# A change to a kernel

A Trainium2 kernel in Tile for eight cores. Each change is traced through the code before it is run; then its result is given, and at the end why.

## The reference

~~~python
import numpy as np
import jax
import jax.numpy as jnp
def _softmax(x, axis=-1):
    return jax.nn.softmax(x, axis=axis)
def _gelu(x):
    return jax.nn.gelu(x, approximate=True)
def _silu(x):
    return jax.nn.silu(x)
def _sigmoid(x):
    return jax.nn.sigmoid(x)
def _layernorm(x, axis=-1, eps=1e-05):
    m = jnp.mean(x, axis=axis, keepdims=True)
    v = jnp.var(x, axis=axis, keepdims=True)
    return (x - m) / jnp.sqrt(v + eps)
def _scatter_add(tgt, idx, src, axis=0):
    return tgt.at[idx].add(src)
def _segment_sum(src, seg, n):
    return jax.ops.segment_sum(src, seg, n)
kernel_name = 'mk_xattn_seq_d1_seqx_r2_543892'
def setup_float32(seed: int=0):
    np.random.seed(seed)
    _w = jnp.asarray
    def _rec_inputs():
        import jax
        import jax.numpy as jnp
        _rk = jax.random.key(0)
        x = -0.0001548 + 1 * jax.random.normal(jax.random.fold_in(_rk, 1), (2, 1024, 640), jnp.float32)
        _lenS = 1024 - jax.random.randint(jax.random.fold_in(_rk, 7), (2,), 0, max(1, 1024 // 4) + 1, jnp.int32)
        _lenS2 = 2048 - jax.random.randint(jax.random.fold_in(_rk, 8), (2,), 0, max(1, 2048 // 4) + 1, jnp.int32)
        _ctx_768P = jax.random.normal(jax.random.fold_in(_rk, 11), (2, 16, 384), jnp.float32)
        _ctx_768c = jax.random.dirichlet(jax.random.fold_in(_rk, 511), 0.3 * jnp.ones((16,), jnp.float32), (2, 2048))
        _ctx_768t = jnp.einsum('bsk,bkd->bsd', _ctx_768c, _ctx_768P)
        _ctx_768t = _ctx_768t * jax.lax.rsqrt(jnp.mean(jnp.square(_ctx_768t)) + 1e-12) * 0.953939
        ctx_768 = 0.00141353 + 0.998943 * (_ctx_768t + 0.3 * jax.random.normal(jax.random.fold_in(_rk, 611), (2, 2048, 384), jnp.float32))
        return (x, ctx_768)
    x, ctx_768 = _rec_inputs()
    def _L0_xattn_setup():
        import jax, jax.numpy as jnp
        import numpy as np
        HEADS = 8
        NUM_TOKENS = 4
        CROSS_ATTENTION_DIM = 384
        def _mha(q, k, v, heads=HEADS):
            B, Sq, H = q.shape
            Sk = k.shape[1]
            d = H // heads
            qh = q.reshape(B, Sq, heads, d).transpose(0, 2, 1, 3)
            kh = k.reshape(B, Sk, heads, d).transpose(0, 2, 1, 3)
            vh = v.reshape(B, Sk, heads, d).transpose(0, 2, 1, 3)
            scores = jnp.einsum('bhqd,bhkd->bhqk', qh, kh) * jnp.asarray(d, q.dtype) ** (-0.5)
            probs = jax.nn.softmax(scores, axis=-1)
            out = jnp.einsum('bhqk,bhkd->bhqd', probs, vh)
            return out.transpose(0, 2, 1, 3).reshape(B, Sq, H)
        key = jax.random.key(0)
        ks = jax.random.split(key, 10)
        B, S, H, CAD, T = (4, 512, 640, CROSS_ATTENTION_DIM, NUM_TOKENS)
        sc = 0.02
        return {'hidden_states': jax.random.normal(ks[0], (B, S, H), jnp.float32), 'encoder_hidden_states': jax.random.normal(ks[1], (B, 77 + T, CAD), jnp.float32), 'Wq': jax.random.normal(ks[2], (H, H), jnp.float32) * sc, 'Wk': jax.random.normal(ks[3], (CAD, H), jnp.float32) * sc, 'Wv': jax.random.normal(ks[4], (CAD, H), jnp.float32) * sc, 'Wq_ca': jax.random.normal(ks[5], (T, H), jnp.float32) * sc, 'Wk_ca': jax.random.normal(ks[6], (CAD, H), jnp.float32) * sc, 'Wv_ca': jax.random.normal(ks[7], (CAD, H), jnp.float32) * sc, 'Wout': jax.random.normal(ks[8], (H, H), jnp.float32) * sc, 'b_out': jnp.zeros((H,), jnp.float32)}
    _L0_xattn_all = _L0_xattn_setup()
    _L0_xattn_in = {k: v for k, v in _L0_xattn_all.items() if k in ('Wq', 'Wk', 'Wv', 'Wq_ca', 'Wk_ca', 'Wv_ca', 'Wout', 'b_out')}
    del _L0_xattn_all
    return {'x': x, 'ctx_768': ctx_768, 'L0_xattn_Wq': _L0_xattn_in['Wq'], 'L0_xattn_Wk': _L0_xattn_in['Wk'], 'L0_xattn_Wv': _L0_xattn_in['Wv'], 'L0_xattn_Wq_ca': _L0_xattn_in['Wq_ca'], 'L0_xattn_Wk_ca': _L0_xattn_in['Wk_ca'], 'L0_xattn_Wv_ca': _L0_xattn_in['Wv_ca'], 'L0_xattn_Wout': _L0_xattn_in['Wout'], 'L0_xattn_b_out': _L0_xattn_in['b_out']}
def reference_float32(x, ctx_768, L0_xattn_Wq, L0_xattn_Wk, L0_xattn_Wv, L0_xattn_Wq_ca, L0_xattn_Wk_ca, L0_xattn_Wv_ca, L0_xattn_Wout, L0_xattn_b_out):
    import jax
    import jax.numpy as jnp
    def _L0_xattn_ref(hidden_states, encoder_hidden_states, Wq, Wk, Wv, Wq_ca, Wk_ca, Wv_ca, Wout, b_out):
        import jax, jax.numpy as jnp
        import numpy as np
        HEADS = 8
        NUM_TOKENS = 4
        CROSS_ATTENTION_DIM = 384
        def _mha(q, k, v, heads=HEADS):
            B, Sq, H = q.shape
            Sk = k.shape[1]
            d = H // heads
            qh = q.reshape(B, Sq, heads, d).transpose(0, 2, 1, 3)
            kh = k.reshape(B, Sk, heads, d).transpose(0, 2, 1, 3)
            vh = v.reshape(B, Sk, heads, d).transpose(0, 2, 1, 3)
            scores = jnp.einsum('bhqd,bhkd->bhqk', qh, kh) * jnp.asarray(d, q.dtype) ** (-0.5)
            probs = jax.nn.softmax(scores, axis=-1)
            out = jnp.einsum('bhqk,bhkd->bhqd', probs, vh)
            return out.transpose(0, 2, 1, 3).reshape(B, Sq, H)
        residual = hidden_states
        unet_size = residual.shape[1]
        end_pos = encoder_hidden_states.shape[1] - NUM_TOKENS
        enc = encoder_hidden_states[:, :end_pos, :]
        ca = encoder_hidden_states[:, end_pos:, :]
        query = hidden_states @ Wq
        keyt = enc @ Wk
        valt = enc @ Wv
        hs = _mha(query, keyt, valt)
        ca_q1 = jnp.einsum('btc,th->bch', ca, Wq_ca)
        indices = np.linspace(0, CROSS_ATTENTION_DIM - 1, unet_size).astype(np.int64)
        ca_q1 = ca_q1[:, indices, :]
        ca_hs1 = _mha(ca_q1, residual, residual)
        ca_q2 = ca_hs1 @ Wq
        ca_k2 = ca @ Wk_ca
        ca_v2 = ca @ Wv_ca
        ca_hs2 = _mha(ca_q2, ca_k2, ca_v2)
        out = hs + ca_hs2
        out = out @ Wout + b_out
        out = out + residual
        return out
    x = _L0_xattn_ref(x, ctx_768, L0_xattn_Wq, L0_xattn_Wk, L0_xattn_Wv, L0_xattn_Wq_ca, L0_xattn_Wk_ca, L0_xattn_Wv_ca, L0_xattn_Wout, L0_xattn_b_out)
    return x
_drawn_inputs = setup_float32
def setup_float32(seed=0):
    import zlib
    import numpy as np
    out = dict(_drawn_inputs(seed))
    spreads = {'L0_xattn_b_out': (0.0, 0.1)}
    factors = {'L0_xattn_Wq': 8.0, 'L0_xattn_Wk': 8.0, 'L0_xattn_Wq_ca': 8.0, 'L0_xattn_Wk_ca': 8.0}
    for name, (base, spread) in spreads.items():
        noise = np.random.default_rng([zlib.crc32(name.encode()), seed]).standard_normal(out[name].shape)
        drawn = base * np.exp(spread * noise) if base else spread * noise
        out[name] = jnp.asarray(drawn.astype(out[name].dtype))
    for name, factor in factors.items():
        out[name] = (out[name] * factor).astype(out[name].dtype)
    return out
def setup_inputs():
    return {k: jnp.asarray(v).astype(jnp.bfloat16) for k, v in setup_float32(0).items()}
def reference(**inputs):
    out = reference_float32(**{k: v.astype(jnp.float32) for k, v in inputs.items()})
    return jax.tree.map(lambda v: v.astype(jnp.bfloat16), out)
~~~

## The kernel

This version passes the check below.

~~~python
from contextlib import ExitStack
import ml_dtypes
import numpy as np
from concourse import bass, mybir
from concourse.libnrt import (
    PhysicalAddress,
    get_dma_mask_from_physical,
    logical_to_physical_core_id,
)
BF = mybir.dt.bfloat16
F32 = mybir.dt.float32
I32 = mybir.dt.int32
AF = mybir.ActivationFunctionType
ALU = mybir.AluOpType
AX = mybir.AxisListType
POOL = mybir.EngineType.Pool
SP = mybir.EngineType.SP
SHIFT = 84.0
U = 99
NK = 2044
ISC = 80.0 ** -0.5
def input_shard_spec():
    return {
        "x": ("core_a", None, None),
        "ctx_768": ("core_a", None, None),
        "L0_xattn_Wk": (None, ("core_b", "hbm")),
        "L0_xattn_Wv": (None, ("core_b", "hbm")),
        "L0_xattn_Wq": (None, ("core_b", "hbm")),
        "L0_xattn_Wk_ca": (None, ("core_b", "hbm")),
        "L0_xattn_Wv_ca": (None, ("core_b", "hbm")),
    }
def _consts():
    hd = np.arange(640)
    m = (hd[:, None] // 80 == np.arange(8)[None, :]).astype(np.float32)
    mask_hd = m.reshape(5, 128, 8).transpose(1, 0, 2).reshape(128, 40)
    p = np.arange(128)
    mask_g = ((p[:, None] % 32) // 4 == np.arange(8)[None, :]).astype(np.float32)
    rep = np.zeros((128, 128), np.float32)
    rep[:4] = p[None, :] % 4 == np.arange(4)[:, None]
    ident = np.eye(128, dtype=np.float32)
    mask_k = np.stack([p < 80, p >= 80, p < 0, p >= 96], axis=1).astype(np.float32)
    cst = np.concatenate([ident, rep, mask_hd, mask_g, mask_k], axis=1).astype(ml_dtypes.bfloat16)
    idx = np.linspace(0, 383, 1024).astype(np.int64)
    e = np.zeros((4, U, 256), np.float32)
    for j in range(4):
        for r in range(256):
            e[j, idx[256 * j + r] - 95 * j, r] = 1.0
    return cst, e.astype(ml_dtypes.bfloat16)
def _peer(arm, rank):
    chip = arm.logical - arm.logical % 8
    phys = logical_to_physical_core_id(chip + rank, arm.node_id_4)
    pa = PhysicalAddress.from_phys(phys, node_id=arm.node_id_4)
    mask = get_dma_mask_from_physical(int(arm) % 128, phys)
    return pa, mask
CH = ((0, 128), (128, 32), (160, 32), (192, 32), (224, 32))
NC = len(CH)
L_MAX, V_MAX = 1e26, 1e11
NCHK = 50
def _transfer(mask, moves, sem):
    return bass.RemoteDMATransfer(
        dma_engine_mask=mask,
        pieces=[
            ([bass.Src(src)], [bass.Dst(dst, rid=pa.rid, pnc=pa.pnc, write_sem=sem.sem)]) for pa, dst, src in moves
        ],
    )
def kernel(tc, ins, outs):
    nc = tc.nc
    out = outs[0]
    x = ins["x"][0]
    ctx = ins["ctx_768"][0]
    Wq, Wk, Wv = ins["L0_xattn_Wq"], ins["L0_xattn_Wk"], ins["L0_xattn_Wv"]
    Wqca, Wkca, Wvca = ins["L0_xattn_Wq_ca"], ins["L0_xattn_Wk_ca"], ins["L0_xattn_Wv_ca"]
    Wout, bout = ins["L0_xattn_Wout"], ins["L0_xattn_b_out"]
    cst_np, e_np = _consts()
    cst_d = nc.inline_tensor(cst_np, name="cst_tab")
    e_d = nc.inline_tensor(e_np, name="e_tab")
    groups = [list(range(8))]
    ENG = {
        mybir.EngineType.PE, mybir.EngineType.Activation, mybir.EngineType.DVE,
        mybir.EngineType.SP, mybir.EngineType.Pool,
    }
    with (
        tc.tile_pool(name="w", bufs=1) as wp,
        tc.tile_pool(name="pt", bufs=7) as ptp,
        tc.tile_pool(name="tmp", bufs=2) as tp,
        tc.tile_pool(name="ps", bufs=2, space=bass.MemoryType.PSUM) as ps,
        tc.tile_pool(name="po", bufs=2, space=bass.MemoryType.PSUM) as po,
        tc.tile_pool(name="pm", bufs=2, space=bass.MemoryType.PSUM) as pm,
        tc.manual_schedule(engines=ENG),
    ):
        def w(name, shape, dt=BF):
            return wp.tile(shape, dt, name=name)
        cst = w("cst", [128, 308])
        ident = cst[:, 0:128]
        rep = cst[0:4, 128:256]
        mhd = cst[:, 256:296].rearrange("p (k h) -> p k h", h=8)
        mg = cst[:, 296:304]
        mk = cst[:, 304:308].rearrange("p (c h) -> p c h", h=2)
        wqca = w("wqca", [4, 640])
        wql = w("wql", [128, 5, 160])
        wkv = w("wkv", [128, 3, 2, 160])
        wqT = w("wqT", [128, 2, 640])
        wkca = w("wkca", [128, 3, 160])
        wvca = w("wvca", [128, 3, 160])
        wpl = w("wpl", [128, 5, 8])
        v2l = w("v2l", [8, 2, 80])
        wpr = w("wpr", [128, 4, 5, 8])
        wo = w("wo", [128, 5, 640])
        xT = w("xT", [128, 5, 1024])
        cT = w("cT", [128, 3, 2048])
        xa = w("xa", [128, 8, 8, 81])
        ca4 = w("ca4", [4, U])
        esel = w("esel", [U, 256])
        KVn = w("KVn", [128, 2, 16, 2, 128])
        QT = w("QT", [128, 8, 2, 128])
        Qn = w("Qn", [128, 4, 2, 128])
        KT = w("KT", [128, 16, 2, 128])
        P1 = w("P1", [128, 8, 800 + 32])
        warm = w("warm", [128, 512])
        def stile():
            return ps.tile([128, 2, 512], F32, name="s")
        def otile():
            return po.tile([128, 512], F32, name="o")
        def mtile():
            return pm.tile([128, 512], F32, name="m")
        flip = [0]
        def stt():
            flip[0] ^= 1
            return otile() if flip[0] else mtile()
        QTv = QT[:].rearrange("p (d t) h q -> p t h d q", t=2)
        kq = lambda t: t.rearrange("(k p) n -> p k n", p=128)
        Vt = lambda kt, h, kk: KVn[:kk, 1, kt, h, 0:81]
        nc.vector.memset(warm[:], 0.0)
        nc.vector.memset(QT[64:128, 0:4].rearrange("p k h q -> p (k h q)").bitcast(F32), 0.0)
        nc.vector.memset(Qn[:].rearrange("p k h q -> p (k h q)").bitcast(F32), 0.0)
        jP = nc.gpsimd.partition_id() % 4
        nc.gpsimd.dma_start(out=ca4[:], in_=ctx[NK:NK + 4, bass.ds(jP * 95, U)])
        nc.gpsimd.dma_start(out=cst[:], in_=cst_d[:, :])
        nc.gpsimd.dma_start(out=wqca[:], in_=Wqca[:, :])
        nc.scalar.dma_start(out=wql[:], in_=kq(Wq[:, :]))
        for i in range(4):
            nc.sync.dma_start_transpose(out=xT[:, :, i * 256:(i + 1) * 256], in_=x[i * 256:(i + 1) * 256, :])
        def ld_ctx(eng, i):
            eng.dma_start_transpose(out=cT[:, :, i * 512:(i + 1) * 512], in_=ctx[i * 512:(i + 1) * 512, :])
        nc.sync.dma_start(out=wkv[:, :, 0, :], in_=kq(Wk[:, :]))
        nc.sync.dma_start(out=wkv[:, :, 1, :], in_=kq(Wv[:, :]))
        for i in range(2):
            nc.sync.dma_start_transpose(out=cT[:, :, i * 256:(i + 1) * 256], in_=ctx[i * 256:(i + 1) * 256, :])
        for i in range(1, 3):
            ld_ctx(nc.sync, i)
        nc.vector.memset(KVn[:, 1, :, :, 80:81], 1.0)
        chk = w("chk", [128, NCHK], F32)
        nc.vector.memset(chk[:], 1.0)
        neg1 = w("neg1", [128, 1], F32)
        nc.vector.memset(neg1[:], -1.0)
        junk = w("junk", [128, 1120])
        nc.gpsimd.memset(KVn[:, 0, :, :, 80:128], 0.0)
        nc.gpsimd.memset(P1[:, :, 792:832], 0.0)
        nc.gpsimd.memset(xa[:, :, :, 80:81], 1.0)
        outr0 = w("outr0", [128, 8, 640])
        outrb = w("outrb", [128, 8, 640])
        outr = [outr0[:], *[outrb[lo - 128:lo - 128 + nr] for lo, nr in CH[1:]]]
        v2bd = w("v2bd", [128, 8, 80])
        p2e = w("p2e", [128, 128])
        cmb = w("cmb", [128, 128])
        hsr = [w(f"hsr{c}", [128, 4, 160]) for c in range(NC)]
        nc.gpsimd.memset(v2bd[:].rearrange("p h d -> p (h d)").bitcast(F32), 0.0)
        nc.gpsimd.memset(p2e[:].bitcast(F32), 0.0)
        nc.gpsimd.memset(cmb[:].bitcast(F32), 0.0)
        for c in range(1, NC):
            nc.gpsimd.memset(hsr[c][:].rearrange("p j n -> p (j n)").bitcast(F32), 0.0)
        hTs = [w(f"hT{c}", [128, 5, nr]) for c, (lo, nr) in enumerate(CH)]
        mw = mtile()
        for i in range(9):
            nc.tensor.matmul(mw[:], lhsT=warm[:, 0:128], rhs=warm[:], start=True, stop=True)
        def q_piece(i, m):
            for h in range(2):
                for k in range(5):
                    nc.tensor.matmul(
                        m[:80, h * 256:h * 256 + 256], lhsT=wql[:, k, h * 80:h * 80 + 80],
                        rhs=xT[:, k, i * 256:(i + 1) * 256], start=k == 0, stop=k == 4,
                    )
            nc.vector.tensor_copy(
                out=QT[:80, 2 * i:2 * i + 2, :, :].rearrange("p t h q -> p h t q"),
                in_=m[:80, :].rearrange("p (h t q) -> p h t q", h=2, t=2),
            )
        def q_nat(i, m):
            for t in range(2):
                for k in range(5):
                    nc.tensor.matmul(
                        m[:, t * 160:t * 160 + 160], lhsT=xT[:, k, i * 256 + t * 128:i * 256 + t * 128 + 128],
                        rhs=wql[:, k, :], start=k == 0, stop=k == 4,
                    )
            nc.vector.tensor_copy(
                out=Qn[:, 2 * i - 4:2 * i - 2, :, 0:80],
                in_=m[:, 0:320].rearrange("p (t h d) -> p t h d", t=2, h=2),
            )
        q_piece(0, otile())
        wbd = w("wbd", [128, 5, 8, 4])
        t0 = pm.tile([128, 5, 4], BF, name="m")
        for k in range(5):
            nc.tensor.transpose(t0[:, k, :], wqca[:, k * 128:(k + 1) * 128], ident[0:4, 0:4])
        nc.vector.tensor_tensor(
            wbd[:], t0[:].unsqueeze(2).broadcast_to([128, 5, 8, 4]),
            mhd.unsqueeze(3).broadcast_to([128, 5, 8, 4]), op=ALU.mult,
        )
        cab = w("cab", [128, 8, U])
        m = mtile()
        nc.tensor.matmul(m[:, 0:U], lhsT=rep, rhs=ca4[:], start=True, stop=True)
        nc.vector.tensor_tensor(
            cab[:], m[:, 0:U].unsqueeze(1).broadcast_to([128, 8, U]),
            mg.unsqueeze(2).broadcast_to([128, 8, U]), op=ALU.mult,
        )
        q_piece(1, otile())
        q_nat(2, otile())
        G = w("G", [128, 256])
        m = mtile()
        for k in range(5):
            for i in range(4):
                nc.tensor.matmul(
                    m[32 * i:32 * i + 32, 0:256], lhsT=wbd[:, k, :, :].rearrange("p h t -> p (h t)"),
                    rhs=xT[:, k, i * 256:(i + 1) * 256], start=k == 0, stop=k == 4,
                    tile_position=(0, 32 * i),
                )
        nc.vector.tensor_copy(out=G[:], in_=m[:, 0:256])
        q_nat(3, mtile())
        def b_scores(sub, n, g):
            st = stile()
            for i in (2 * g, 2 * g + 1):
                nc.tensor.matmul(
                    st[:, i % 2, 0:4 * U], lhsT=G[32 * i:32 * i + 32, sub * 128:sub * 128 + 128],
                    rhs=cab[32 * i:32 * i + 32, 4 * n:4 * n + 4, :].rearrange("p h u -> p (h u)"),
                    start=True, stop=True, tile_position=(32 * i, 0),
                )
            nc.scalar.activation(
                out=P1[:, 4 * g:4 * g + 4, :].rearrange("p (i s) f -> p i s f", s=2)[
                    :, :, sub, 4 * n * U:4 * n * U + 4 * U],
                in_=st[:, :, 0:4 * U], func=AF.Exp, scale=ISC,
            )
        def kv_tile(kt):
            m = stt() if kt < 10 else mtile()
            for k in range(3):
                nc.tensor.matmul(
                    m[:, 0:320], lhsT=cT[:, k, kt * 128:(kt + 1) * 128],
                    rhs=wkv[:, k, :, :].rearrange("p a n -> p (a n)"), start=k == 0, stop=k == 2,
                )
            nc.vector.tensor_copy(
                out=KVn[:, :, kt, :, 0:80], in_=m[:, 0:320].rearrange("p (a h d) -> p a h d", a=2, h=2)
            )
        def kt_tr(n):
            nc.sync.dma_start_transpose(
                out=KT[:, 4 * n:4 * n + 4, :, :].rearrange("p k h q -> p (k h) q"),
                in_=KVn[:, 0, 4 * n:4 * n + 4, :, :].rearrange("p k h d -> p (k h d)"),
            )
        def b_pair(sub, n):
            b_scores(sub, n, 0)
            b_scores(sub, n, 1)
        nc.sync.dma_start_transpose(
            out=QT[:, 4:8, :, :].rearrange("p k h q -> p (k h) q"), in_=Qn[:].rearrange("p k h d -> p (k h d)")
        )
        hsf = w("hsf", [128, 8, 1280])
        outf = w("outf", [128, 8, 1280])
        xn = hsf[:, 0:4, :].rearrange("p k n -> p (k n)").rearrange("p (k n) -> p k n", n=640)
        def ld_xn(g):
            nc.sync.dma_start(
                out=xn[:, 4 * g:4 * g + 4, :],
                in_=x[g * 512:(g + 1) * 512, :].rearrange("(k p) n -> p k n", p=128),
            )
        b_pair(0, 0)
        kv_tile(0)
        kv_tile(1)
        kv_tile(2)
        b_pair(0, 1)
        kv_tile(3)
        kt_tr(0)
        ld_ctx(nc.sync, 3)
        ld_xn(0)
        kv_tile(4)
        kv_tile(5)
        b_pair(1, 0)
        kv_tile(6)
        kv_tile(7)
        kt_tr(1)
        ld_xn(1)
        kv_tile(8)
        b_pair(1, 1)
        kv_tile(9)
        car = w("car", [128, 3, 2, 4])
        def xa_copy(eng, g):
            eng.tensor_copy(out=xa[:, g, :, 0:80], in_=xn[:, g, :].rearrange("p (h d) -> p h d", d=80))
        for g in range(5):
            xa_copy(nc.gpsimd, g)
        nc.gpsimd.tensor_copy(out=car[:], in_=cT[:, :, NK:NK + 4].unsqueeze(2).broadcast_to([128, 3, 2, 4]))
        for lo, nr in CH[1:]:
            nc.gpsimd.tensor_copy(out=cmb[0:nr, lo - 128:lo - 128 + nr], in_=ident[0:nr, 0:nr])
        xb = [w("xb0", [128, 640], F32), w("xb1", [128, 4, 160], F32)]
        xo = [w("xo0", [128, 640]), w("xo1", [128, 4, 160])]
        br = [w("br0", [128, 640]), w("br1", [128, 160])]
        xb0, br0 = xb[0], br[0]
        def late_loads():
            nc.sync.dma_start(out=wkca[:, 0:2, :], in_=kq(Wkca[0:256, :]))
            nc.sync.dma_start(out=wkca[:, 2, :], in_=Wkca[256:384, :])
            nc.sync.dma_start(out=wvca[:], in_=kq(Wvca[:, :]))
            jS = nc.sync.partition_id() % 4
            brow = bout[:].rearrange("(o n) -> o n", o=1)
            nc.sync.dma_start(out=esel[:], in_=e_d[bass.ds(jS, 1), :, :].rearrange("a u r -> (a u) r"))
            for k in range(5):
                nc.sync.dma_start(out=wo[:, k, :], in_=Wout[k * 128:(k + 1) * 128, :])
            for e, (lo, nr) in enumerate(CH[0:2]):
                ns = 128 // nr
                wd = 640 // ns
                for n in range(ns):
                    ro = slice(nr * n, nr * n + nr)
                    src = x[bass.ds(jS * 256 + lo, 128), n * wd:n * wd + wd]
                    if e:
                        src = src.rearrange("(c p) n -> p c n", p=nr)
                    nc.sync.dma_start(out=xo[e][ro], in_=src)
                    nc.sync.dma_start(out=br[e][ro, :], in_=brow[:, n * wd:n * wd + wd].broadcast_to([nr, wd]))
        def late_sums():
            nc.gpsimd.tensor_tensor(xb0[:], xo[0][:], br0[:], op=ALU.add)
            nc.gpsimd.tensor_tensor(xb[1][:], xo[1][:], br[1][:].unsqueeze(1).broadcast_to([128, 4, 160]), op=ALU.add)
        c1 = w("c1", [128, 8, 80])
        r1 = chk[:, 32:40].unsqueeze(2)
        c1T = w("c1T", [128, 5, U])
        mx = w("mx", [U, 8, 1], F32)
        d2 = w("d2", [U, 8, 4], F32)
        sm = w("sm", [U, 8, 1], F32)
        p2 = w("p2", [U, 8, 4])
        k2bd = w("k2bd", [128, 2, 2, 4])
        fill = []
        def finite(src, rows, col):
            nc.vector.tensor_scalar(
                out=junk[:rows, 0:src.free_size()], in0=src, scalar1=0.0, scalar2=1.0, op0=ALU.mult, op1=ALU.add,
                accum_out=chk[:rows, col:col + 1],
            )
        def b_av(n):
            o = mtile()
            o4 = o[:, 0:324].rearrange("p (h d) -> p h d", d=81)
            for h in range(4):
                def one(h=h):
                    for kt in range(8):
                        hh = 4 * n + h
                        nc.tensor.matmul(
                            o4[:, h, :], lhsT=P1[:, kt, hh * U:hh * U + 128], rhs=xa[:, kt, hh, :],
                            start=kt == 0, stop=kt == 7,
                        )
                    if h == 3:
                        nc.vector.reciprocal(r1[:U, 4 * n:4 * n + 4, :], o4[:U, :, 80:81])
                        nc.vector.tensor_copy(
                            out=chk[:U, 40 + 4 * n:44 + 4 * n].unsqueeze(2), in_=o4[:U, :, 80:81]
                        )
                        nc.vector.tensor_tensor(
                            c1[:U, 4 * n:4 * n + 4, :], o4[:U, :, 0:80],
                            r1[:U, 4 * n:4 * n + 4, :].broadcast_to([U, 4, 80]), op=ALU.mult,
                        )
                yield one
        def b_late():
            yield from b_av(0)
            yield from b_av(1)
            def tr():
                c1f = c1[:U].rearrange("p h d -> p (h d)")
                finite(c1f, U, 48)
                t1 = pm.tile([128, 5, 100], BF, name="m")
                for k in range(5):
                    nc.tensor.transpose(t1[:, k, 0:U], c1f[:, k * 128:(k + 1) * 128], ident[:U, :U])
                nc.vector.tensor_copy(out=c1T[:], in_=t1[:, :, 0:U])
            yield tr
            def sc2():
                o = mtile()
                for m in range(5):
                    nc.tensor.matmul(
                        o[:U, 0:32], lhsT=c1T[:, m, :], rhs=wpr[:, :, m, :], start=m == 0, stop=m == 4,
                    )
                sc = o[:U, 0:32].rearrange("p (h t) -> p h t", t=4)
                nc.vector.reduce_max(mx[:], sc, axis=AX.X)
                nc.vector.tensor_tensor(d2[:], sc, mx[:].broadcast_to([U, 8, 4]), op=ALU.subtract)
                nc.scalar.activation(out=d2[:], in_=d2[:], func=AF.Exp, scale=ISC)
                nc.vector.reduce_sum(sm[:], d2[:], axis=AX.X)
                nc.vector.reciprocal(sm[:], sm[:])
                nc.vector.tensor_tensor(p2[:], d2[:], sm[:].broadcast_to([U, 8, 4]), op=ALU.mult)
                return p2
            box = []
            yield lambda: box.append(sc2())
            def ex():
                o = mtile()
                for n in (0, 64):
                    nc.tensor.matmul(
                        o[n:n + 32, 0:128], lhsT=box[0][:].rearrange("p h t -> p (h t)"),
                        rhs=esel[:, 2 * n:2 * n + 128], start=True, stop=True, tile_position=(0, n),
                    )
                for n, dst in ((0, p2e), (64, cmb)):
                    nc.vector.tensor_copy(out=dst[n:n + 32], in_=o[n:n + 32, 0:128])
            yield ex
        def own_heads():
            o = mtile()
            o2 = o[:, 0:8].rearrange("p (c t) -> p c t", t=4)
            for c in range(2):
                for k in range(3):
                    nc.tensor.matmul(
                        o2[:, c, :], lhsT=wkca[:, k, 32 * c:32 * c + 128], rhs=cT[:, k, NK:NK + 4],
                        start=k == 0, stop=k == 2,
                    )
            o8 = o[:8, 64:224]
            for k in range(3):
                nc.tensor.matmul(
                    o8, lhsT=car[:, k, :, :].rearrange("p h t -> p (h t)"), rhs=wvca[:, k, :],
                    start=k == 0, stop=k == 2,
                )
            nc.vector.tensor_tensor(
                k2bd[:], o2.unsqueeze(2).broadcast_to([128, 2, 2, 4]),
                mk.unsqueeze(3).broadcast_to([128, 2, 2, 4]), op=ALU.mult,
            )
            nc.vector.tensor_tensor(
                v2l[:], o8.rearrange("p (h d) -> p h d", d=80),
                mg[:8, 0:2].unsqueeze(2).broadcast_to([8, 2, 80]), op=ALU.mult,
            )
        def own_wp():
            o = mtile()
            o5 = o[:, 0:40].rearrange("p (m u) -> p m u", u=8)
            for m in range(5):
                for c in range(2):
                    nc.tensor.matmul(
                        o5[:, m, :], lhsT=wqT[:, c, m * 128:(m + 1) * 128],
                        rhs=k2bd[:, c, :, :].rearrange("p h t -> p (h t)"), start=c == 0, stop=c == 1,
                    )
            nc.vector.tensor_copy(out=wpl[:], in_=o5)
        done = {}
        def fused(cc, key, mask, moves, sem):
            cc.remote_dma_fused([_transfer(mask, moves, sem)], local_sem=cc.sems[2 * NC + 4])
            done[key] = done.get(key, 0) + bin(mask).count("1")
        def send_own(cc):
            for arm in tc.SwitchCoreId([POOL], n=256):
                r = arm.logical % 8
                b0, jj = r - r % 4, r % 4
                by_mask = {}
                for d in range(4):
                    pa, mask = _peer(arm, b0 + d)
                    by_mask.setdefault(mask, []).append((pa, wpr[:, jj, :, :], wpl[:]))
                    src = v2l[:].rearrange("p h d -> p (h d)")
                    dst = [v2bd[8 * jj:8 * jj + 8, 2 * jj:2 * jj + 2, :].rearrange("p h d -> p (h d)")]
                    dst += [q[64 + 8 * jj:72 + 8 * jj, jj, :] for q in hsr[1:]]
                    by_mask[mask] += [(pa, q, src) for q in dst]
                for mask, moves in by_mask.items():
                    fused(cc, int(arm), mask, moves, cc.sems[2 * NC + 3])
        def wait_own(cc):
            for arm in tc.SwitchCoreId([POOL], n=256):
                r = arm.logical % 8
                tot = sum(bin(_peer(arm, r - r % 4 + q)[1]).count("1") for q in range(4))
                cc.wait_inc(cc.sems[2 * NC + 3], tot, acquire=[wpr[:], v2bd[0:32], *[q[64:96] for q in hsr[1:]]])
        cnt = w("cnt", [128, 1], F32)
        flr = w("flr", [128, 9], F32)
        nc.gpsimd.memset(flr[:, 8:9], -8.0 * NCHK)
        ngrp = [nr * 4 // 128 for lo, nr in CH]
        g0 = [sum(ngrp[:c]) for c in range(NC)]
        HS = w("HS", [128, 8, 160])
        hsn = [HS[:, g0[c]:g0[c] + ngrp[c], :] for c in range(NC)]
        def send_hs(cc, c):
            nr = CH[c][1]
            g = 128 // nr
            for arm in tc.SwitchCoreId([POOL], n=256):
                r = arm.logical % 8
                b0, jj = r - r % 4, r % 4
                by_mask = {}
                for d in range(4):
                    pa, mask = _peer(arm, b0 + d)
                    src = hsn[c][nr * (d % g):nr * (d % g) + nr, d // g, :]
                    by_mask.setdefault(mask, []).append((pa, hsr[c][:nr, jj, :], src))
                for mask, moves in by_mask.items():
                    fused(cc, int(arm), mask, moves, cc.sems[c])
                if c == NC - 1:
                    by_mask = {}
                    for q in range(8):
                        pa, mask = _peer(arm, q)
                        by_mask.setdefault(mask, []).append((pa, flr[:, r:r + 1], cnt[:]))
                    for mask, moves in by_mask.items():
                        fused(cc, int(arm), mask, moves, cc.sems[2 * NC])
        def wait_flr(cc):
            for arm in tc.SwitchCoreId([POOL], n=256):
                tot = sum(bin(_peer(arm, q)[1]).count("1") for q in range(8))
                cc.wait_inc(cc.sems[2 * NC], tot, acquire=[flr[:, 0:8]])
        def wait_hs(cc, c):
            for arm in tc.SwitchCoreId([POOL], n=256):
                r = arm.logical % 8
                tot = sum(bin(_peer(arm, r - r % 4 + q)[1]).count("1") for q in range(4))
                cc.wait_inc(cc.sems[c], tot, acquire=[hsr[c][:CH[c][1]]])
        def res_sem(cc, c, r):
            return cc.sems[2 * NC + 5] if c == NC - 1 and r >= 4 else cc.sems[NC + c]
        def send_res(cc, c, res, n=0):
            nr = CH[c][1]
            for arm in tc.SwitchCoreId([POOL], n=256):
                r = arm.logical % 8
                pa, mask = _peer(arm, 0)
                if c == 0:
                    parts = [(outr[c][:, r, n * 320:n * 320 + 320], res[:, n * 320:n * 320 + 320])]
                else:
                    ns = 128 // nr
                    wd = 640 // ns
                    hw = wd // 2 if c == NC - 1 else wd
                    parts = [
                        (outr[c][:, r, n * wd + e:n * wd + e + hw], res[nr * n:nr * n + nr, e:e + hw])
                        for e in range(0, wd, hw) for n in range(ns)
                    ]
                for e in range(0, len(parts), 4):
                    fused(cc, int(arm), mask, [(pa, dst, src) for dst, src in parts[e:e + 4]], res_sem(cc, c, r))
                if c == NC - 1:
                    cc.wait_inc(
                        cc.sems[2 * NC + 4], done[int(arm)], acquire_for_writing=[HS[:], wpl[:], v2l[:], cnt[:]],
                        block_collective=True,
                    )
        def store(cc, c):
            lo, nr = CH[c]
            ov = out[:, :, :].rearrange("b (d q) n -> q (b d) n", d=4)[lo:lo + nr]
            k = 4 if c else 1
            for arm in tc.SwitchCoreId([POOL, SP], n=256):
                if arm.logical % 8 == 0:
                    half = 4 if c == NC - 1 else 8
                    for q in (4, 0) if c == NC - 1 else range(0, 8, k):
                        if q % half == 0:
                            tot = sum(bin(_peer(arm, j)[1]).count("1") for j in range(q, q + half)) * (2 if c in (0, NC - 1) else 1)
                            cc.wait_inc(res_sem(cc, c, q), tot, acquire=[outr[c][:, q:q + half, :]])
                        nc.sync.dma_start(out=ov[:, q:q + k, :], in_=outr[c][:, q:q + k, :])
        def out_proj(cc, c):
            lo, nr = CH[c]
            hr = hsr[c][:].rearrange("p j n -> p (j n)")
            v2f = v2bd[:].rearrange("p h d -> p (h d)")
            hT = hTs[c]
            ns = 128 // nr
            wd = 640 // ns
            res = w(f"res{c}", [128, wd])
            xbc = xb[1][:, c - 1, :] if c else None
            def trs(a, b):
                mt = mtile()
                for m in range(a, b):
                    oo = mt[:, (m - a) * nr:(m - a) * nr + nr]
                    if c:
                        nc.tensor.matmul(
                            oo, lhsT=hr[:, m * 128:(m + 1) * 128], rhs=cmb[:, lo - 128:lo - 128 + nr],
                            start=True, stop=True,
                        )
                        continue
                    nc.tensor.matmul(oo, lhsT=hr[:, m * 128:(m + 1) * 128], rhs=ident, start=True, stop=False)
                    nc.tensor.matmul(
                        oo, lhsT=v2f[:, m * 128:(m + 1) * 128], rhs=p2e[:], start=False, stop=True,
                    )
                src = mt[:, 0:(b - a) * nr].rearrange("p (m q) -> p m q", q=nr)
                if c < 3:
                    nc.vector.tensor_copy(out=hT[:, a:b, :], in_=src)
                else:
                    nc.scalar.copy(out=hT[:, a:b, :], in_=src)
            if c == 0:
                yield lambda: trs(0, 4)
                yield lambda: trs(4, 5)
                for n in range(2):
                    def mm(n=n):
                        mt = mtile()
                        for k in range(5):
                            nc.tensor.matmul(
                                mt[:, 0:320], lhsT=hT[:, k, :], rhs=wo[:, k, n * 320:(n + 1) * 320],
                                start=k == 0, stop=k == 4,
                            )
                        nc.vector.tensor_tensor(
                            res[:, n * 320:(n + 1) * 320], mt[:, 0:320], xb0[:, n * 320:(n + 1) * 320], op=ALU.subtract
                        )
                    yield mm
                    yield lambda n=n: send_res(cc, c, res, n)
                return
            else:
                yield lambda: trs(0, 5)
                hw = wd // 2 if c == NC - 1 else wd
                mts = [mtile() if c < 3 else stile()[:, 0, :]]
                if hw < wd:
                    mts.append(mtile())
                def mm(e):
                    mt = mts[e]
                    for k in range(5):
                        for n in range(ns):
                            nc.tensor.matmul(
                                mt[nr * n:nr * n + nr, 0:hw], lhsT=hT[:, k, :],
                                rhs=wo[:, k, n * wd + e * hw:n * wd + e * hw + hw], start=k == 0, stop=k == 4,
                                tile_position=(0, nr * n),
                            )
                    nc.vector.tensor_tensor(
                        res[:, e * hw:e * hw + hw], mt[:, 0:hw], xbc[:, e * hw:e * hw + hw], op=ALU.subtract
                    )
                yield lambda: [mm(e) for e in range(wd // hw)]
            yield lambda: send_res(cc, c, res)
        AHEAD = [2] * 6 + [3] * 4 + [4] * 32
        steps = [(c, i) for c, (lo, nr) in enumerate(CH) for i in range(16 * nr // 128)]
        NS = len(steps)
        acc = {}
        def scores(i):
            c, t = steps[i]
            lo, nr = CH[c]
            kp = 128 // nr
            s = stile()
            sf = s[:].rearrange("p a n -> p (a n)")
            for a in range(kp):
                for h in range(2):
                    o0 = (a * 2 + h) * 4 * nr
                    nc.tensor.matmul(
                        sf[:, o0:o0 + 4 * nr], lhsT=KT[:, kp * t + a, h, :], rhs=QTv[:, lo // 128, h, :, lo % 128:lo % 128 + nr],
                        start=True, stop=True,
                    )
            P = ptp.tile([128, 1024], BF, name="P")
            nc.scalar.activation(out=P[:], in_=sf, func=AF.Exp, scale=ISC, bias=-SHIFT)
            return P
        def av(i, P):
            c, t = steps[i]
            nr = CH[c][1]
            kp = 128 // nr
            ng = ngrp[c]
            if t == 0:
                if c == 0:
                    acc[c] = [otile()[:, 0:324].rearrange("p (g e) -> p g e", e=81) for h in range(2)]
                else:
                    o = otile()[:, 0:2 * ng * 81].rearrange("p (h g e) -> p h g e", h=2, e=81)
                    acc[c] = o
            for a in range(kp):
                kt = kp * t + a
                kk = 128 if kt < 15 else 124
                for h in range(2):
                    for g in range(ng):
                        o0 = (a * 2 + h) * 4 * nr + g * 128
                        o = acc[c][h][:, g, :] if c == 0 else acc[c][:, h, g, :]
                        nc.tensor.matmul(
                            o, lhsT=P[:kk, o0:o0 + 128], rhs=Vt(kt, h, kk),
                            start=kt == 0 and g == 0 and (h == 0 or c == 0), stop=kt == 15, skip_group_check=True,
                        )
        def evac(c):
            ng = ngrp[c]
            hv = hsn[c].rearrange("p g (h d) -> p h g d", h=2)
            rc, lc = [
                chk[:, q + 2 * g0[c]:q + 2 * g0[c] + 2 * ng].rearrange("p (h g o) -> p h g o", h=2, o=1)
                for q in (0, 16)
            ]
            for h in range(2 if c == 0 else 1):
                sl = slice(h, h + 1) if c == 0 else slice(0, 2)
                o = acc[c][h].unsqueeze(1) if c == 0 else acc[c]
                nc.vector.reciprocal(rc[:, sl], o[:, :, :, 80:81])
                nc.vector.tensor_copy(out=lc[:, sl], in_=o[:, :, :, 80:81])
                nc.vector.tensor_tensor(
                    hv[:, sl], o[:, :, :, 0:80], rc[:, sl].broadcast_to([128, 1 if c == 0 else 2, ng, 80]),
                    op=ALU.mult,
                )
        def kv23():
            for kt in range(10, 16):
                yield lambda kt=kt: kv_tile(kt)
                if kt == 11:
                    kt_tr(2)
                    for c in range(2):
                        nc.sync.dma_start_transpose(
                            out=wqT[:, c:c + 1, :], in_=Wq[:, 32 * c:32 * c + 128]
                        )
            kt_tr(3)
            for g in range(5, 8):
                xa_copy(nc.vector, g)
            late_loads()
        flag = w("flag", [1, 1], I32)
        def count():
            t1 = w("t1", [128, NCHK], F32)
            nc.vector.tensor_scalar(
                out=t1[:], in0=chk[:], scalar1=L_MAX, scalar2=0.0, op0=ALU.is_le, op1=ALU.add, accum_out=cnt[:],
            )
        def v_bound():
            vm = w("vm", [128, 1], F32)
            nc.vector.tensor_reduce(
                out=vm[:], in_=KVn[:, 1, :, :, 0:80], axis=AX.XYZ, op=ALU.max, apply_absolute_value=True,
            )
            nc.vector.tensor_scalar(
                out=chk[:, 49:50], in0=vm[:], scalar1=L_MAX / V_MAX, scalar2=None, op0=ALU.mult,
            )
        def flag_load():
            m = stile()[:, 0, :]
            nc.tensor.matmul(m[0:1, 0:9], lhsT=neg1[:], rhs=flr[:], start=True, stop=True)
            with nc.allow_low_precision("integers below 2^24"):
                nc.vector.reduce_sum(flag[:], m[0:1, 0:9], axis=AX.X)
        def fallback(cc):
            pid = nc.vector.partition_id()
            jF = nc.sync.partition_id() % 4
            xf_ = xT[:].rearrange("p k n -> p (k n)")
            hsx = xf_[:, 0:1280].rearrange("p (c g n) -> p c g n", c=2, g=4)
            resf = xf_[:, 1280:2560].rearrange("p (c n) -> p c n", c=2)
            dg = xf_[:, 2560:3584].rearrange("p (q n) -> p q n", q=8)
            xf = xf_[:, 3584:4224]
            ones = xf_[:, 4224:4352]
            nc.vector.memset(ones, 1.0)
            m8 = w("m8", [128, 8], F32)
            mb = w("mb", [128, 8])
            mf = w("mf", [128, 8], F32)
            def neg_diag(n, rows):
                nc.vector.tensor_scalar(
                    out=mb[:rows, 0:n], in0=m8[:rows, 0:n], scalar1=-1.0, scalar2=None, op0=ALU.mult,
                )
                nc.vector.tensor_copy(out=mf[:rows, 0:n], in_=mb[:rows, 0:n])
                for q in range(n):
                    nc.vector.tensor_scalar(
                        out=dg[:rows, q, :rows], in0=ident[:rows, :rows], scalar1=mf[:rows, q:q + 1],
                        scalar2=None, op0=ALU.mult,
                    )
            m4 = w("m4", [128, 4], F32)
            for c in range(2):
                lo = 128 * c
                for h in range(2):
                    for d in range(4):
                        for n in range(4):
                            m = mtile()
                            nc.tensor.matmul(
                                m[:], lhsT=QTv[:, c, h, d, :], rhs=KT[:, 4 * n:4 * n + 4, h, :],
                                start=True, stop=True,
                            )
                            nc.vector.reduce_max(m4[:, n:n + 1], m[:, 0:512 if n < 3 else 508], axis=AX.X)
                        nc.vector.reduce_max(m8[:, 4 * h + d:4 * h + d + 1], m4[:], axis=AX.X)
                neg_diag(8, 128)
                oh = [otile()[:, 0:324].rearrange("p (g e) -> p g e", e=81) for h in range(2)]
                for kt in range(16):
                    kk = 128 if kt < 15 else 124
                    st = stile()
                    for h in range(2):
                        nc.tensor.matmul(
                            st[:, h, :], lhsT=KT[:, kt, h, :], rhs=QTv[:, c, h, :, :], start=True, stop=False,
                        )
                        nc.tensor.matmul(
                            st[:, h, :], lhsT=ones, rhs=dg[:, 4 * h:4 * h + 4, :], start=False, stop=True,
                        )
                    P = ptp.tile([128, 2, 512], BF, name="P")
                    nc.scalar.activation(out=P[:kk], in_=st[:kk], func=AF.Exp, scale=ISC)
                    for h in range(2):
                        for d in range(4):
                            nc.tensor.matmul(
                                oh[h][:, d, :], lhsT=P[:kk, h, d * 128:d * 128 + 128], rhs=Vt(kt, h, kk),
                                start=kt == 0 and d == 0, stop=kt == 15, skip_group_check=True,
                            )
                hv = hsx[:, c, :, :].rearrange("p g (h d) -> p h g d", h=2)
                for h in range(2):
                    nc.vector.reciprocal(chk[:, 0:4].unsqueeze(2), oh[h][:, :, 80:81])
                    nc.vector.tensor_tensor(
                        hv[:, h], oh[h][:, :, 0:80], chk[:, 0:4].unsqueeze(2).broadcast_to([128, 4, 80]), op=ALU.mult,
                    )
            for n in range(2):
                for h in range(4):
                    hh = 4 * n + h
                    st = [stile() for _ in range(2)]
                    for i in range(4):
                        nc.tensor.matmul(
                            st[i // 2][:U, i % 2, 0:256], lhsT=cab[32 * i:32 * i + 32, hh, :],
                            rhs=G[32 * i:32 * i + 32, :], start=True, stop=True, tile_position=(32 * i, 0),
                        )
                    for q in range(2):
                        nc.vector.reduce_max(m4[:U, q:q + 1], st[q][:U, :, 0:256], axis=AX.XY)
                    nc.vector.reduce_max(m8[:U, hh:hh + 1], m4[:U, 0:2], axis=AX.X)
            neg_diag(8, U)
            for n in range(2):
                for sub in range(2):
                    for g in range(2):
                        st = stile()
                        for i in (2 * g, 2 * g + 1):
                            nc.tensor.matmul(
                                st[:, i % 2, 0:4 * U], lhsT=ones[:U], rhs=dg[:U, 4 * n:4 * n + 4, :U],
                                start=True, stop=False,
                            )
                            nc.tensor.matmul(
                                st[:, i % 2, 0:4 * U], lhsT=G[32 * i:32 * i + 32, sub * 128:sub * 128 + 128],
                                rhs=cab[32 * i:32 * i + 32, 4 * n:4 * n + 4, :].rearrange("p h u -> p (h u)"),
                                start=False, stop=True, tile_position=(32 * i, 0),
                            )
                        nc.scalar.activation(
                            out=P1[:, 4 * g:4 * g + 4, :].rearrange("p (i s) f -> p i s f", s=2)[
                                :, :, sub, 4 * n * U:4 * n * U + 4 * U],
                            in_=st[:, :, 0:4 * U], func=AF.Exp, scale=ISC,
                        )
            drain(b_late())
            cc.remote_dma_broadcast_einops(
                hsf[:], xf_[:, 0:1280], remote_sem=cc.sems[2 * NC + 1], repeat="R p f -> S p R f"
            )
            cc.wait_inc(cc.sems[2 * NC + 1], 16, acquire=[hsf[:]])
            hf = hsf[:].rearrange("p r (u n) -> p (r u) n", n=160)
            for c in range(2):
                nc.sync.dma_start(out=xf, in_=x[bass.ds(jF * 256 + 128 * c, 128), :])
                for jj in range(4):
                    nc.vector.tensor_copy(
                        out=hsr[0][:, jj, :].unsqueeze(1),
                        in_=hf[:, bass.ds((pid // 4) * 32 + (pid % 4) + (8 * jj + 4 * c), 1), :],
                    )
                hr = hsr[0][:].rearrange("p j n -> p (j n)")
                v2f = v2bd[:].rearrange("p h d -> p (h d)")
                for m in range(5):
                    mt = mtile()
                    nc.tensor.matmul(
                        mt[:, 0:128], lhsT=hr[:, m * 128:(m + 1) * 128], rhs=ident, start=True, stop=False,
                    )
                    if c == 0:
                        nc.tensor.matmul(
                            mt[:, 0:128], lhsT=v2f[:, m * 128:(m + 1) * 128], rhs=p2e[:], start=False, stop=True,
                        )
                    else:
                        nc.tensor.matmul(
                            mt[:, 0:128], lhsT=hsr[1][64:96].rearrange("p j n -> p (j n)")[:, m * 128:(m + 1) * 128],
                            rhs=cmb[64:96], start=False, stop=True, tile_position=(64, 0),
                        )
                    nc.vector.tensor_copy(out=hTs[0][:, m, :], in_=mt[:, 0:128])
                nc.vector.tensor_tensor(xb0[:], xf, br0[:], op=ALU.add)
                for n in range(2):
                    mt = mtile()
                    for k in range(5):
                        nc.tensor.matmul(
                            mt[:, 0:320], lhsT=hTs[0][:, k, :], rhs=wo[:, k, n * 320:(n + 1) * 320],
                            start=k == 0, stop=k == 4,
                        )
                    nc.vector.tensor_tensor(
                        resf[:, c, n * 320:(n + 1) * 320], mt[:, 0:320], xb0[:, n * 320:(n + 1) * 320], op=ALU.add
                    )
            cc.remote_dma_broadcast_einops(
                outf[:], xf_[:, 1280:2560], remote_sem=cc.sems[2 * NC + 2], repeat="R p f -> S p R f"
            )
            cc.wait_inc(cc.sems[2 * NC + 2], 16, acquire=[outf[:]])
            ov = out[:, :, :].rearrange("b (d c p) n -> c p (b d) n", d=4, c=2)
            for c in range(2):
                nc.sync.dma_start(out=ov[c], in_=outf[:, :, c * 640:c * 640 + 640])
        def keep_warm(n):
            mt = mtile()
            for _ in range(n):
                nc.tensor.matmul(mt[:], lhsT=warm[:, 0:128], rhs=warm[:], start=True, stop=True)
        def pull(g):
            for f in g:
                f()
                return True
            return False
        def drain(g):
            while pull(g):
                pass
        gb = b_late()
        kg = kv23()
        fillers = [(0, 960, kg)] * 4 + [(3, 0, kg)]
        fillers += [(4, 648, gb), (4, 648, gb), (5, 648, gb), (6, 648, gb)]
        fillers += [(q, 648, gb) for q in (8, 9, 10, 11)] + [(12, 495, gb), (13, 200, gb), (15, 256, gb)]
        with ExitStack() as es:
            cc = None
            og = {}
            Ps = {}
            for i in range(2):
                pull(kg)
                Ps[i] = scores(i)
            for i in range(NS):
                c, t = steps[i]
                if i == 5:
                    cc = es.enter_context(tc.collective(
                        replica_groups=groups, sems=2 * NC + 6,
                        shared_outs=[*[q[:CH[e][1]] for e, q in enumerate(hsr)], *outr, wpr[:], v2bd[0:32], *[q[64:96] for q in hsr[1:]], flr[:, 0:8], hsf[:], outf[:]],
                    ))
                    og = {q: out_proj(cc, q) for q in range(NC)}
                if i == 0:
                    pull(fillers.pop(0)[2])
                while len(Ps) < AHEAD[i] + 1 and i + len(Ps) < NS:
                    Ps[i + len(Ps)] = scores(i + len(Ps))
                if i in (22, 26):
                    pull(og[i // 4 - 4])
                if i in (23, 27):
                    drain(og[i // 4 - 4])
                av(i, Ps.pop(i))
                if i == 18:
                    pull(og[0])
                    pull(og[0])
                if i == 7:
                    own_heads()
                if i == 8:
                    own_wp()
                    send_own(cc)
                    late_sums()
                if i == 9:
                    v_bound()
                if i == 13:
                    wait_own(cc)
                if t == 16 * CH[c][1] // 128 - 1:
                    evac(c)
                    if c == NC - 1:
                        count()
                    send_hs(cc, c)
                if i == 19:
                    drain(og[0])
                used = 0
                while fillers and used < 1200 and fillers[0][0] <= i:
                    e, k, g = fillers.pop(0)
                    pull(g)
                    used += k
                if i == 17:
                    drain(gb)
                    wait_hs(cc, 0)
                if i in (21, 25):
                    wait_hs(cc, i // 4 - 4)
                    store(cc, i // 4 - 5)
            store(cc, 2)
            wait_hs(cc, 3)
            pull(og[3])
            keep_warm(1)
            drain(og[3])
            wait_hs(cc, 4)
            wait_flr(cc)
            pull(og[4])
            flag_load()
            drain(og[4])
            store(cc, 3)
            store(cc, 4)
            fv = nc.values_load(flag[0:1, 0:1], min_val=0, max_val=NCHK * 1024)
            with tc.If(fv > 0):
                fallback(cc)
~~~

## The check

Each version is built for the chip and then run in the instruction-level simulator with its race detector on. The run must end, and the outputs must be finite and agree with the reference within bounds. A version can fail by a data race, a semaphore race, a deadlock, NaN or inf, wrong values, a read of memory that it has not written, or a refusal by the build. The simulator fills memory that was never written with NaN and refuses most reads of bytes that still belong to an earlier tile. Tile gives a tile its slot at its first write; tiles of one tag take their slots in the order in which the code first writes them, while other ready work may be reordered; a deadlock over slots is found when the kernel is built. The race detector takes semaphore waits and drains, with what follows from them, as order. Queue order serves between TensorE's matmuls and transposes, except in the row-tile case below; on another engine it does not order a compute instruction's write after an earlier compute instruction's read, whatever the distance. It also counts as data races, when nothing orders them, two engines on one PSUM bank and 32-partition quadrant, reads included; two matmuls from different row tiles of one tiling mode into one bank and quadrant; and two Pool instructions in which different Q7 cores both read or both write the same 16 partitions, the cores being counted from each operand's start partition. A wait on an engine's compute instruction covers its earlier compute instructions. Most reads of SBUF or PSUM bytes last written under another tensor's name are refused, padding included.

## Change 1, to the kernel above

~~~diff
--- before.py
+++ after.py
@@ -15,7 +15,7 @@
 AX = mybir.AxisListType
 POOL = mybir.EngineType.Pool
 SP = mybir.EngineType.SP
-SHIFT = 84.0
+SHIFT = -78.0
 U = 99
 NK = 2044
 ISC = 80.0 ** -0.5
~~~

### Trace

1. The diff has one hunk. `SHIFT = 84.0` becomes `SHIFT = -78.0`. It is read once, in `scores`: `nc.scalar.activation(out=P[:], in_=sf, func=AF.Exp, scale=ISC, bias=-SHIFT)`. No shape, tag, slot, bank, semaphore or index moves; only the values in the `P` tiles and everything computed from them change.

2. Legality of the operand. The bias goes from -84.0 to +78.0. The Trainium skill's ScalarE page states `out = func(scale * in + bias)`, with an immediate or a per-partition bias, so a positive constant is legal. `P` is still bf16 in SBUF and its source is still PSUM. The new bias adds no pool tile in the kernel.

3. Size of the exponents. `Wq` has spread 0.02·8 = 0.16, so Q has spread about 0.16·sqrt(640) = 4.05. `Wk` has the same 0.16 and ctx is near unit scale, so K has about 0.16·sqrt(384) = 3.1. A dot product over 80 elements times `80 ** -0.5` has spread about 12.7. A row of 2044 keys therefore has a maximum near 40, and the largest rows exceed 55. Before: exp(40-84) is about 1e-19 and exp(60-84) about 4e-11, both finite. After: the exponents are 118 and 138.

4. Does bf16 or fp32 hold exp(118)? The fp32 limit is about 3.4e38, or e^88.7, and bf16 has the same exponent range. Overflow begins at a scaled score of 10.7, which is less than one spread. About a fifth of the entries of `P` in the first tile, i = 0, should already be inf.

5. Through `av(0, ...)`: `rhs=Vt(kt, h, kk)` holds V of both signs plus the column of ones. Column 80 sums to inf. In columns 0 to 79, inf times positive and negative V adds +inf and -inf, giving NaN. In a middle trip (i = 8) and the last step of chunk 0 (i = 15) the sums stay non-finite. `evac(0)` then writes reciprocal(inf) = 0 and multiplies NaN by 0, so `hsn[0]` holds NaN. `send_hs` carries it to `hsr[0]`, and `out_proj` into `res0` and `outr`, which `store(cc, 0)` puts into `out`.

6. Is this caught and repaired? `evac` copies the sums into `chk`, and `count` tests `op0=ALU.is_le` against `L_MAX` = 1e26. Inf fails the test, so `cnt` drops below 50. `flag_load` forms 8·50·128 = 51200 minus the counts, hence positive on all eight cores, and `tc.If(fv > 0)` enters `fallback`. The positive flag does not exceed `max_val=NCHK * 1024` = 51200.

7. Does `fallback` read a poisoned buffer? It recomputes maxima from `QTv` and `KT`, which are finite. It puts minus the maximum in through `dg` and uses Exp without SHIFT, so exponents stay near 0. `hsr[0]` is overwritten from `hf`; `hsr[1][64:96]` holds `v2l` rows sent by `send_own`, not NaN. `chk[:, 0:4]` is rewritten before use, and `p2e` and `cmb` are refilled by `drain(b_late())`. `out` is finally rewritten from `outf`. In printed order no NaN leaks into the final values, so the values themselves could end correct.

8. Do the other paths change? `b_scores` uses no bias, so `P1`, `c1` and `d2` are as before. `v_bound` depends on V alone. No wait disappears, and the branch's memory traffic was built before as well; only its execution is new. Its two broadcasts each have their own semaphore and a wait for 16, sems[11] and sems[12] of 16.

9. The open point is the intermediate state: inf in `P`, NaN in PSUM, `HS`, `hsr`, `res` and the first stores. The check names finite outputs, and its list of failures includes NaN or inf. The printed lines do not show whether the simulator stops at the first non-finite result or only inspects the final arrays.

10. Weighing. Overflow in the very first `P` tile is certain on every schedule and precedes anything in the branch. The recovery through `fv` looks sound and would make a pass possible if intermediates go uninspected. A race or wrong value inside the newly executed branch is a lesser possibility. The forecast is a stop on inf or NaN produced before the fallback can replace it.

Verdict before the run: it produces NaN or inf (chance of passing: 36 in 100).

### Result

The version produced NaN or inf.

~~~text
concourse.bass_interp.WorkerFailure: Worker process crashed during simulation: 1 (exit code 1), 2 (exit code 1), 3 (exit code 1), 4 (exit code 1), 5 (exit code 1), 6 (exit code 1), 7 (exit code 1), 8 (exit code 1)
Worker 1 raised bass_rust.NonfiniteError: dt.float32@s_403_set:[[1024, 128], [1, 1024]]_acted has 24048 nonfinite elements, 18.34716796875%
(The other workers' errors are in this exception's `raised`, and on stderr.)
~~~

## Trying a fix

Step 4 found this: Worker 1's 24048 nonfinite elements are 18.347 % of 128 x 1024 = 131072, the size of `sf`'s Exp result. The new value already carries the minus that `bias=-SHIFT` applies again. Passing `SHIFT` unchanged keeps the changed line and gives bias -78.

~~~diff
--- before.py
+++ after.py
@@ -603,5 +603,5 @@
                     )
             P = ptp.tile([128, 1024], BF, name="P")
-            nc.scalar.activation(out=P[:], in_=sf, func=AF.Exp, scale=ISC, bias=-SHIFT)
+            nc.scalar.activation(out=P[:], in_=sf, func=AF.Exp, scale=ISC, bias=SHIFT)
             return P
         def av(i, P):
~~~

With bias -78, `P` overflows only above a scaled score near 166, and a sum passes `L_MAX` = 1e26 only near 137. Every unnormalised term grows by e^6, about 400, against the passing kernel, and the division in `evac` cancels that factor. Small rows move further from underflow. No tile, wait or bank changes. The small risk is a row large enough to enter `fallback`, so a pass is very likely. Chance of passing: 96 in 100.

The patched version passed the check.

The pass confirms that the bias -78 removes the overflow; the patched version was not run on a chip. The fault is cured and the changed line is kept, though its effect, a bias of +78, is taken back; `SHIFT = 78.0` beside `bias=-SHIFT` would do as well. It does not prove that `evac`'s values reach `out`. "The small risk is a row large enough to enter `fallback`" is false: the main path ends in `op=ALU.subtract`, where the reference adds, so this pass needed the branch.

## Why change 1 failed

The rule is that the constant added inside Exp plus the largest scaled score must stay below 88.7. Before the change the bias of -84 allowed scores up to about 172.7. `fallback` protects only the final output, too late for a checker that stops at the first overflow. On a chip the printed code shows no harm, since the fallback overwrites the output, so only the checker objects.

The trace in hindsight. The outcome and its cause were right: steps 3 and 4 decided it. The result settles step 9's doubt: the simulator stops at a nonfinite intermediate.

Step 8 is false in "only its execution is new". The main path computes `mt` minus `xb0` (`op=ALU.subtract`), while the reference adds the residual and bias and `fallback` uses `op=ALU.add`. The passing kernel and the patched version must both have taken the branch. A likely trigger is `chk` columns 0 to 15, which hold reciprocals of the sums: one exceeds 1e26 once a row's log-sum of scaled scores is below about 24 with the bias -84, or about 18 with -78. Step 10 repeats the error with "newly executed branch". Recovery from inf and NaN was not run, since the patched version forms none in `P`.

To carry over. When a softmax shift constant changes, compare the largest scaled score with 88.7 minus the magnitude and sign of what Exp really adds, here `-SHIFT`: this simulator stops there, even where a later fallback would replace the output.
